# A change to a kernel

A Trainium2 kernel in Tile for eight cores. Each change is traced through the code before it is run; then its result is given, and at the end why.

## The inputs

From the reference program:

~~~python
kernel_name = 'mk_xattn_ffn_d1_seqx_r4_076a68'
~~~

The reference program's inputs, by name, type and shape, before any split over the cores:

~~~text
x: bfloat16 [4, 512, 1024]
ctx_4096: bfloat16 [4, 64, 1024]
L0_xattn_Wq: bfloat16 [1536, 1024]
L0_xattn_Wk: bfloat16 [384, 1024]
L0_xattn_Wv: bfloat16 [384, 1024]
L0_xattn_Wo: bfloat16 [1024, 1536]
L0_ffn_gate_w: bfloat16 [1024, 8]
L0_ffn_up_w: bfloat16 [1024, 2048]
L0_ffn_down_w: bfloat16 [2048, 1024]
L0_ffn_fc1_w: bfloat16 [1024, 512]
L0_ffn_fc2_w: bfloat16 [512, 1024]
L0_ffn_expert_w: bfloat16 [512, 512]
L0_ffn_ln_gamma: bfloat16 [1024]
L0_ffn_ln_beta: bfloat16 [1024]
~~~

## The kernel

This version passes the check below.

~~~python
from concourse import mybir
import concourse.bass as bass
from concourse.masks import make_identity
from concourse.replica_groups import get_cc_xor_peer_info
BF = mybir.dt.bfloat16
F32 = mybir.dt.float32
I32 = mybir.dt.int32
ALU = mybir.AluOpType
AF = mybir.ActivationFunctionType
POOL = mybir.EngineType.Pool
PE, SP = mybir.EngineType.PE, mybir.EngineType.SP
EPS = 1e-5
SCALE = 96.0 ** -0.5
ALL = [list(range(8))]
ARMS = 256
def input_shard_spec():
    return {
        "x": (("core_a", "core_b"), "hbm", None),
        "ctx_4096": (("core_a", "core_b"), None, None),
    }
def route(arm, xor):
    p = get_cc_xor_peer_info(arm.logical, xor, node_id_4=arm.node_id_4)
    return dict(pid=p.peer_pid, routing_id=p.peer_routing_id, dma_engine_mask=p.peer_dma_mask)
def kernel(tc, ins, outs):
    nc = tc.nc
    x, ctx = ins["x"], ins["ctx_4096"]
    Wq, Wk, Wv, Wo = (ins["L0_xattn_" + n] for n in ("Wq", "Wk", "Wv", "Wo"))
    gate_w, up_w, down_w, fc1_w, fc2_w, exp_w, gamma, beta = (
        ins["L0_ffn_" + n]
        for n in ("gate_w", "up_w", "down_w", "fc1_w", "fc2_w", "expert_w", "ln_gamma", "ln_beta")
    )
    out = outs[0]
    with (
        tc.sbuf_pool(name="w", bufs=1) as wp,
        tc.sbuf_pool(name="a", bufs=1) as ap,
        tc.sbuf_pool(name="t", bufs=2) as tp,
        tc.psum_pool(name="psb", bufs=2) as psb,
        tc.psum_pool(name="pss", bufs=4) as pss,
        tc.manual_schedule(engines={PE, SP}),
    ):
        wsrc = wp.tile([128, 512], BF, name="wsrc")
        nc.vector.memset(wsrc[:], 0.0)
        eps = wp.tile([128, 1], F32, name="eps")
        nc.vector.memset(eps[:], EPS)
        warm = pss.tile([128, 512], F32, name="sm")
        for _ in range(11):
            nc.tensor.matmul(warm[:], lhsT=wsrc[:, :128], rhs=wsrc[:], start=True, stop=True)
        wdst = wp.tile([128, 1], F32, name="wdst")
        nc.scalar.activation(wdst[:], eps[:], AF.Sqrt)
        xo = ap.tile([128, 2, 1024], BF, name="xo")
        for t in range(2):
            nc.sync.dma_start(out=xo[:, t, :], in_=x[0, t * 128 : t * 128 + 128, :])
        hT = ap.tile([128, 8, 320], BF, name="hT")
        nc.sync.dma_start_transpose(out=hT[:, :, 256:320], in_=ctx[0])
        def load_T(w, rows, name, tag=None, width=None, cuts=()):
            n = w.shape[1] // 128
            full = wp.tile([128, width or n * rows], BF, name=name, tag=tag or name)
            t = full[:, : n * rows].rearrange("p (k r) -> p k r", r=rows)
            wfull[name] = full
            for a, b in zip((0,) + cuts, cuts + (rows,)):
                nc.sync.dma_start_transpose(out=t[:, :, a:b], in_=w[a:b, :])
                marks.append(t[0:1, 0, b - 1 : b])
            return t
        def load_N(w, name, pieces=1, tag=None):
            n = w.shape[0] // 128
            t = wp.tile([128, n, w.shape[1]], BF, name=name, tag=tag or name)
            for i in range(pieces):
                a, b = i * n // pieces, (i + 1) * n // pieces
                nc.sync.dma_start(out=t[:, a:b, :], in_=w[a * 128 : b * 128, :].rearrange("(k p) n -> p k n", p=128))
            return t
        wfull, marks = {}, []
        WkT = load_T(Wk, 384, "WkT")
        WvT = load_T(Wv, 384, "WvT")
        WqT = load_T(Wq, 1536, "WqT", tag="bigA", width=16384, cuts=(384, 768))
        ident = wp.tile([128, 128], BF, name="ident")
        make_identity(nc, ident[:])
        ones = wp.tile([128, 128], BF, name="ones")
        nc.gpsimd.memset(ones[:], 1.0)
        V = nc.vector
        def rsqrt(var, r):
            nc.scalar.activation(r, var, AF.Sqrt, bias=eps[:, 0:1])
            V.reciprocal(r, r)
        def ln_stats(srcs):
            st = tp.tile([128, len(srcs), 6], F32, name="st")
            for i, s in enumerate(srcs):
                V.bn_stats(out=st[:, i, :], in_=s)
            mv = tp.tile([128, 2], F32, name="mv")
            V.bn_aggr(out=mv[:], in_=st[:].rearrange("p a b -> p (a b)"))
            r = tp.tile([128, 1], F32, name="r")
            rsqrt(mv[:, 1:2], r[:])
            return mv, r
        cnt = [0]
        def evac(o, i):
            cnt[0] += 1
            (nc.vector.tensor_copy if cnt[0] % 2 else nc.scalar.copy)(o, i)
        def ln(src):
            mv, r = ln_stats([src[:, :512], src[:, 512:]])
            xn = tp.tile([128, 1024], BF, name="xn")
            V.tensor_scalar(
                out=xn[:], in0=src, scalar1=mv[:, 0:1], scalar2=r[:, 0:1], op0=ALU.subtract, op1=ALU.mult
            )
            return xn
        def tr(xn, dst, cp=evac):
            for g in range(2):
                pt = pss.tile([128, 4, 128], BF, name="sm")
                for j in range(4):
                    nc.tensor.transpose(pt[:, j, :], xn[:, (4 * g + j) * 128 : (4 * g + j + 1) * 128], ident[:])
                cp(dst[:, 4 * g : 4 * g + 4, :], pt[:])
        for t in range(2):
            tr(ln(xo[:, t, :]), hT[:, :, t * 128 : (t + 1) * 128])
        PIECES = [(0, 0, 96, 0, 0), (0, 96, 32, 1, 0), (1, 0, 32, 1, 32), (1, 32, 32, 1, 64), (1, 64, 64, 2, 0),
                  (2, 0, 32, 2, 64), (2, 32, 32, 3, 0), (2, 64, 32, 3, 32), (2, 96, 32, 3, 64)]
        def proj96(WT, base, dst, n, w, dve):
            ps = pss.tile([128, 512], F32, name="sm")
            for k in range(8):
                nc.tensor.matmul(
                    ps[:, :n],
                    lhsT=WT[:, k, base + 128 * w : base + 128 * w + 128],
                    rhs=hT[:, k, 0:n],
                    start=(k == 0),
                    stop=(k == 7),
                )
            for tl, p0, c, h, d0 in PIECES:
                if tl == w:
                    (nc.vector.tensor_copy if h in dve else nc.scalar.copy)(dst[d0 : d0 + c, h, 0:n], ps[p0 : p0 + c, :n])
        kT = ap.tile([96, 4, 320], BF, name="kT")
        kO = ap.tile([96, 4, 320], BF, name="kO")
        vT = ap.tile([128, 2, 4, 97], BF, name="vT")
        vO = ap.tile([128, 2, 4, 97], BF, name="vO")
        vC = ap.tile([128, 4, 97], BF, name="vC")
        for w in range(3):
            proj96(WkT, 0, kT, 320, w, (0, 2))
        nc.gpsimd.memset(vT[:, :, :, 96:97], 1.0)
        nc.gpsimd.memset(vC[:], 0.0)
        for g in range(4):
            lo = 64 * (g % 2)
            nc.gpsimd.memset(vC[lo : lo + 64, g, 96:97], 1.0)
        for t in range(2):
            ps = pss.tile([128, 512], F32, name="sm")
            for k in range(8):
                nc.tensor.matmul(
                    ps[:, :384], lhsT=hT[:, k, t * 128 : (t + 1) * 128], rhs=WvT[:, k, :], start=(k == 0), stop=(k == 7)
                )
            evac(vT[:, t, :, 0:96], ps[:, :384].rearrange("p (h d) -> p h d", d=96))
        ps = pss.tile([128, 512], F32, name="sm")
        for k in range(8):
            for j in range(2):
                nc.tensor.matmul(
                    ps[64 * j : 64 * j + 64, :384],
                    lhsT=hT[:, k, 256:320],
                    rhs=WvT[:, k, :],
                    start=(k == 0),
                    stop=(k == 7),
                )
        for j in range(2):
            evac(
                vC[64 * j : 64 * j + 64, j::2, 0:96],
                ps[64 * j : 64 * j + 64, :384].rearrange("p (h d) -> p h d", d=96)[:, j::2, :],
            )
        for m in marks:
            nc.gpsimd.tensor_copy(kO[0:1, 0, 0:1], m[0:1])
        with tc.collective(replica_groups=ALL, shared_outs=[kO[:], vO[:]], sems=2, alternate_barrier_sems=True) as cc:
            for arm in tc.SwitchCoreId([POOL], n=ARMS):
                r = route(arm, 1)
                n = r["dma_engine_mask"].bit_count()
                cc.remote_dma(kO[:], kT[:], remote_sem=cc.sems[0], **r)
                cc.remote_dma(vO[:], vT[:], remote_sem=cc.sems[1], **r)
                cc.wait_inc(cc.sems[0], n, acquire=[kO[:]])
                cc.wait_inc(cc.sems[1], n, acquire=[vO[:]])
        wfull["WoT"] = wp.tile([128, 16384], BF, name="WoT", tag="bigB")
        WoT = wfull["WoT"][:, :12288].rearrange("p (k r) -> p k r", r=1024)
        nc.gpsimd.tensor_copy(WoT[0:1, 0, 0:1], kO[0:1, 0, 0:1])
        nc.gpsimd.tensor_copy(WoT[0:1, 0, 0:1], vO[0:1, 0, 0, 0:1])
        for a in (0, 512):
            nc.sync.dma_start_transpose(out=WoT[:, :, a : a + 512], in_=Wo[a : a + 512, :])
        nc.gpsimd.memset(wfull["WoT"][:, 12288:16384], 0.0)
        up = wp.tile([128, 8, 2048], BF, name="up")
        fc1 = wp.tile([128, 8, 512], BF, name="fc1")
        nc.sync.dma_start(out=fc1[:], in_=fc1_w[:, :].rearrange("(k p) n -> p k n", p=128))
        gw = load_N(gate_w, "gw")
        for i in range(2):
            nc.sync.dma_start(
                out=up[:, 4 * i : 4 * i + 4, :], in_=up_w[512 * i : 512 * i + 512, :].rearrange("(k p) n -> p k n", p=128)
            )
        ex = load_N(exp_w, "ex")
        fc2 = load_N(fc2_w, "fc2")
        gb = wp.tile([128, 2, 1024], BF, name="gb", tag="WvT")
        gam, bet = gb[:, 0, :], gb[:, 1, :]
        gs = {f: ap.tile([128, 1024 // f], BF, name="gs%d" % f) for f in (2, 4)}
        nc.sync.dma_start(out=gam, in_=gamma[:].unsqueeze(0).to_broadcast([128, 1024]))
        nc.sync.dma_start(out=bet, in_=beta[:].unsqueeze(0).to_broadcast([128, 1024]))
        for f, g in gs.items():
            n, w = 128 // f, 1024 // f
            for j in range(f):
                nc.sync.dma_start(
                    out=g[n * j : n * j + n, :], in_=gamma[w * j : w * j + w].unsqueeze(0).to_broadcast([n, w])
                )
        dn = load_N(down_w, "dn", 2, tag="bigA")
        qT = ap.tile([128, 16, 256], BF, name="qT")[0:96]
        oT = ap.tile([128, 12, 256], BF, name="oT")
        P, PT, OB = {}, {}, {}
        def Q(g, w):
            proj96(WqT, 384 * g, qT[:, 4 * g : 4 * g + 4, :], 256, w, ((0, 2), (0, 1, 2), range(4), range(4))[g])
        def S(g, t):
            if t % 2 == 0:
                P[g, t // 2] = tp.tile([128, 2, 1024], BF, name="P", bufs=6)
            src = kT if t < 2 else kO
            ps = psb.tile([128, 2, 512], F32, name="big")
            for j in range(2):
                nc.tensor.matmul(
                    ps[:, j, :],
                    lhsT=src[:, g, (t % 2) * 128 : (t % 2) * 128 + 128],
                    rhs=qT[:, 4 * g + 2 * j : 4 * g + 2 * j + 2, :],
                    start=True,
                    stop=True,
                )
            nc.scalar.activation(P[g, t // 2][:, t % 2, :], ps[:].rearrange("p a b -> p (a b)"), AF.Exp, scale=SCALE)
        def T(g0):
            pt = PT[g0] = PT[g0 + 1] = tp.tile([128, 1024], BF, name="pt")
            ps = psb.tile([128, 2, 512], F32, name="big")
            for j in range(2):
                for g in range(2):
                    nc.tensor.matmul(
                        ps[64 * g : 64 * g + 64, j, :],
                        lhsT=kT[:, g0 + g, 256:320],
                        rhs=qT[:, 4 * (g0 + g) + 2 * j : 4 * (g0 + g) + 2 * j + 2, :],
                        start=True,
                        stop=True,
                    )
            nc.scalar.activation(pt[:], ps[:].rearrange("p a b -> p (a b)"), AF.Exp, scale=SCALE)
        def AV(g, q):
            ps = pss.tile([128, 512], F32, name="sm")
            for h in range(4):
                c0 = h * 256 + q * 128
                o = ps[:, h * 97 : h * 97 + 97]
                for t in range(4):
                    vv = (vT if t < 2 else vO)[:, t % 2, g, :]
                    nc.tensor.matmul(
                        o, lhsT=P[g, t // 2][:, t % 2, c0 : c0 + 128], rhs=vv, start=(t == 0), stop=False
                    )
                nc.tensor.matmul(o, lhsT=PT[g][:, c0 : c0 + 128], rhs=vC[:, g, :], start=False, stop=True)
            pv = ps[:, 0:388].rearrange("p (h d) -> p h d", d=97)
            rc = tp.tile([128, 4, 1], F32, name="rc")
            nc.vector.reciprocal(rc[:], pv[:, :, 96:97])
            ob = OB[g, q] = tp.tile([128, 384], BF, name="ob", bufs=3)
            nc.vector.tensor_tensor(
                out=ob[:].rearrange("p (h d) -> p h d", d=96),
                in0=pv[:, :, 0:96],
                in1=rc[:].to_broadcast([128, 4, 96]),
                op=ALU.mult,
            )
        def OT(g, q):
            pt2 = pss.tile([128, 3, 128], BF, name="sm")
            for j in range(3):
                nc.tensor.transpose(pt2[:, j, :], OB[g, q][:, 128 * j : 128 * j + 128], ident[:])
            V.tensor_copy(oT[:, 3 * g : 3 * g + 3, q * 128 : q * 128 + 128], pt2[:])
        Q(0, 0), Q(0, 1), Q(0, 2)
        Q(1, 0), Q(1, 1), S(0, 0), Q(1, 2), S(0, 1)
        Q(2, 0), T(0), Q(2, 1), S(0, 2), Q(2, 2), S(0, 3)
        S(1, 0), S(1, 1), AV(0, 0), S(1, 2), AV(0, 1), OT(0, 0), S(1, 3), OT(0, 1)
        S(2, 0), Q(3, 0), S(2, 1), Q(3, 1), S(2, 2), Q(3, 2), S(2, 3), AV(1, 0), T(2), AV(1, 1)
        S(3, 0), OT(1, 0), S(3, 1), AV(2, 0), S(3, 2), OT(1, 1), S(3, 3), AV(2, 1), OT(2, 0), AV(3, 0), OT(2, 1), AV(3, 1)
        x1 = [tp.tile([128, 1024], F32, name="x1", tag="P", bufs=6) for _ in range(2)]
        nT = ap.tile([128, 8, 256], BF, name="nT", tag="hT")
        rwb = ap.tile([128, 256], F32, name="rwb")
        xn2 = [None, None]
        def wo(q, ps, n, cs):
            for c in cs:
                nc.tensor.matmul(
                    ps,
                    lhsT=oT[:, c, q * 128 : q * 128 + 128],
                    rhs=WoT[:, c, n * 512 : n * 512 + 512],
                    start=(c == 0),
                    stop=(c == 11),
                )
        st2 = [tp.tile([128, 2, 6], F32, name="st2") for _ in range(2)]
        def add_x(q, ps, n):
            cs = slice(n * 512, n * 512 + 512)
            V.tensor_tensor(out=x1[q][:, cs], in0=ps, in1=xo[:, q, cs], op=ALU.add)
            V.bn_stats(out=st2[q][:, n, :], in_=x1[q][:, cs])
        def ln2(q):
            mv = tp.tile([128, 2], F32, name="mv")
            V.bn_aggr(out=mv[:], in_=st2[q][:].rearrange("p a b -> p (a b)"))
            r = tp.tile([128, 1], F32, name="r")
            rsqrt(mv[:, 1:2], r[:])
            xn2[q] = tp.tile([128, 1024], BF, name="xn")
            V.tensor_scalar(
                out=xn2[q][:], in0=x1[q][:], scalar1=mv[:, 0:1], scalar2=r[:, 0:1], op0=ALU.subtract, op1=ALU.mult
            )
        def bank():
            return psb.tile([128, 2, 512], F32, name="big")[:, 0, :]
        pw = [bank(), bank()]
        wo(0, pw[0], 0, range(9))
        wo(0, pw[1], 1, range(3))
        OT(3, 0)
        wo(0, pw[1], 1, range(3, 6))
        wo(0, pw[0], 0, range(9, 12))
        add_x(0, pw[0], 0)
        OT(3, 1)
        wo(0, pw[1], 1, range(6, 12))
        add_x(0, pw[1], 1)
        ln2(0)
        pw = [bank(), bank()]
        for c in range(0, 8, 4):
            for n in range(2):
                wo(1, pw[n], n, range(c, c + 4))
        tr(xn2[0], nT[:, :, 0:128])
        for n in range(2):
            wo(1, pw[n], n, range(8, 12))
        for n in range(2):
            add_x(1, pw[n], n)
        ln2(1)
        ev = wfull["WoT"]
        GROUPS = [(0, 1), (128, 2), (192, 4), (224, 4)]
        sizes = [8192 // f for _, f in GROUPS]
        evs = [
            ev[:, sum(sizes[:i]) : sum(sizes[: i + 1])].rearrange("p (s c) -> p s c", s=8) for i in range(4)
        ]
        xe = wp.tile([128, 2, 4, 256], BF, name="xe", tag="WkT")
        xl, eo = xe[:, 0], xe[:, 1]
        xbc = ap.tile([128, 2048], BF, name="xbc", tag="qT")
        res = [xbc[:, sum(sizes[:i]) // 8 : sum(sizes[: i + 1]) // 8] for i in range(4)]
        pms = {}
        for f in (2, 4):
            n = 128 // f
            pms[f] = ap.tile([128, 128], F32, name="pm%d" % f)
            for i in range(f):
                for j in range(f):
                    nc.gpsimd.tensor_scalar(
                        out=pms[f][n * i : n * i + n, n * j : n * j + n],
                        in0=ident[n * i : n * i + n, n * i : n * i + n],
                        scalar1=1.0 / f,
                        scalar2=None,
                        op0=ALU.mult,
                    )
        def residual(i):
            r0, f = GROUPS[i]
            n, w, t, p = 128 // f, 1024 // f, r0 // 128, r0 % 128
            for j in range(f):
                nc.gpsimd.tensor_tensor(
                    out=res[i][n * j : n * j + n, :],
                    in0=x1[t][p : p + n, w * j : w * j + w],
                    in1=bet[p : p + n, w * j : w * j + w],
                    op=ALU.add,
                )
        def gate(q):
            rows = slice(q * 128, q * 128 + 128)
            ps = pss.tile([128, 512], F32, name="sm")
            for k in range(8):
                nc.tensor.matmul(ps[:, :8], lhsT=nT[:, k, rows], rhs=gw[:, k, :], start=(k == 0), stop=(k == 7))
            m8 = tp.tile([128, 8], F32, name="m8")
            V.max(out=m8[:], in_=ps[:, :8])
            rw = tp.tile([128, 1], F32, name="rw")
            V.tensor_tensor(out=rw[:], in0=m8[:, 0:1], in1=m8[:, 1:2], op=ALU.add)
            dg = tp.tile([128, 2, 128], BF, name="dg")
            V.tensor_scalar(out=dg[:, 0, :], in0=ident[:], scalar1=rw[:, 0:1], scalar2=None, op0=ALU.mult)
            V.scalar_tensor_tensor(
                out=dg[:, 1, :], in0=ident[:], scalar=rw[:, 0:1], in1=dg[:, 0, :], op0=ALU.mult, op1=ALU.subtract
            )
            return dg
        def lat1(q):
            rows = slice(q * 128, q * 128 + 128)
            ps = pss.tile([128, 4, 128], F32, name="sm")
            for m in range(4):
                for k in range(8):
                    nc.tensor.matmul(
                        ps[:, m, :],
                        lhsT=fc1[:, k, m * 128 : m * 128 + 128],
                        rhs=nT[:, k, rows],
                        start=(k == 0),
                        stop=(k == 7),
                    )
            nc.scalar.copy(xl[:, :, rows], ps[:])
        def lat2(q, dg):
            rows = slice(q * 128, q * 128 + 128)
            ps2 = pss.tile([128, 512], F32, name="sm")
            for j in range(2):
                nc.tensor.matmul(ps2[:, :128], lhsT=ones[:], rhs=dg[:, j, :], start=(j == 0), stop=(j == 1))
            nc.scalar.copy(rwb[:, rows], ps2[:, :128])
            ps = pss.tile([128, 4, 128], F32, name="sm")
            for m in range(4):
                for k in range(4):
                    nc.tensor.matmul(
                        ps[:, m, :],
                        lhsT=ex[:, k, m * 128 : m * 128 + 128],
                        rhs=xl[:, k, rows],
                        start=(k == 0),
                        stop=(k == 3),
                    )
            V.tensor_tensor(
                out=eo[:, :, rows],
                in0=ps[:],
                in1=rwb[:, rows].unsqueeze(1).to_broadcast([128, 4, 128]),
                op=ALU.mult,
            )
        def upj(q, h, i4):
            rows = slice(q * 128, q * 128 + 128)
            ps = pss.tile([128, 4, 128], F32, name="sm")
            for i in range(4):
                for k in range(8):
                    nc.tensor.matmul(
                        ps[:, i, :],
                        lhsT=up[:, k, (4 * i4 + i) * 128 : (4 * i4 + i + 1) * 128],
                        rhs=nT[:, k, rows],
                        start=(k == 0),
                        stop=(k == 7),
                    )
            r = tp.tile([128, 4, 128], BF, name="relu")
            nc.scalar.activation(r[:], ps[:], AF.Relu)
            V.tensor_tensor(out=h[:, 4 * i4 : 4 * i4 + 4, :], in0=r[:], in1=r[:], op=ALU.mult)
        def out_rows(i):
            r0, f = GROUPS[i]
            n, w, t, p = 128 // f, 1024 // f, r0 // 128, r0 % 128
            halves = 2 if f == 1 else 1
            w2 = 512 if f == 1 else w
            st = tp.tile([128, 2, 6], F32, name="st")
            pp = []
            for b in range(halves):
                ps = pss.tile([128, 512], F32, name="sm")
                for m in range(20):
                    l, wt = (eo[:, m, r0 : r0 + n], fc2[:, m, :]) if m < 4 else (h[t][:, m - 4, p : p + n], dn[:, m - 4, :])
                    for j in range(f):
                        nc.tensor.matmul(
                            ps[n * j : n * j + n, :w2],
                            lhsT=l,
                            rhs=wt[:, (b + j) * w2 : (b + j + 1) * w2],
                            start=(m == 0),
                            stop=(m == 19),
                            **({"tile_position": (0, n * j)} if f == 4 else {}),
                        )
                V.bn_stats(out=st[:, b, :], in_=ps[:, :w2])
                pp.append(ps)
            return st, pp, w2
        def finish(i, st, pp, w2):
            f = GROUPS[i][1]
            mv = tp.tile([128, 3], F32, name="mv3")
            V.bn_aggr(out=mv[:, 0:2], in_=st[:, 0 : len(pp), :].rearrange("p a b -> p (a b)"))
            var, mean, gm = mv[:, 1:2], mv[:, 0:1], gam
            if f > 1:
                gm = gs[f]
                V.scalar_tensor_tensor(out=var, in0=mean, scalar=mean, in1=var, op0=ALU.mult, op1=ALU.add)
                V.tensor_scalar(out=mv[:, 2:3], in0=mean, scalar1=-1.0, scalar2=None, op0=ALU.mult)
                pc = pss.tile([128, 512], F32, name="sm")
                nc.tensor.matmul(pc[:, 0:3], lhsT=pms[f][:], rhs=mv[:], start=True, stop=True)
                d = tp.tile([128, 4], F32, name="d")
                V.tensor_copy(d[:, 0:3], pc[:, 0:3])
                V.scalar_tensor_tensor(
                    out=d[:, 3:4], in0=d[:, 0:1], scalar=d[:, 2:3], in1=d[:, 1:2], op0=ALU.mult, op1=ALU.add
                )
                mean, var = d[:, 0:1], d[:, 3:4]
            r = tp.tile([128, 1], F32, name="r")
            t1 = []
            for b, ps in enumerate(pp):
                z = tp.tile([128, 512], BF, name="z")
                V.scalar_tensor_tensor(
                    out=z[:, :w2], in0=ps[:, :w2], scalar=mean, in1=gm[:, b * w2 : b * w2 + w2], op0=ALU.subtract, op1=ALU.mult
                )
                t1.append(z)
            rsqrt(var, r[:])
            for b, z in enumerate(t1):
                cs = slice(b * w2, b * w2 + w2)
                V.scalar_tensor_tensor(
                    out=evs[i][:, 0, cs], in0=z[:, :w2], scalar=r[:, 0:1], in1=res[i][:, cs], op0=ALU.mult, op1=ALU.add
                )
        def send(cc, i):
            view = evs[i]
            for arm in tc.SwitchCoreId([POOL], n=ARMS):
                rank = arm.logical % 8
                if rank:
                    cc.remote_dma(view[:, rank, :], view[:, 0, :], remote_sem=cc.sems[i], **route(arm, rank))
                else:
                    if i == 0:
                        cc.wait_entry_barrier(synchronizes=[ev[:]])
                    total = sum(route(arm, s)["dma_engine_mask"].bit_count() for s in range(1, 8))
                    cc.wait_inc(cc.sems[i], total, acquire=[view[:, 1:8, :]])
        dst = out[:, :, :].rearrange("b (hh r) c -> r (b hh) c", hh=2)
        def store(i):
            r0, f = GROUPS[i]
            n, w = 128 // f, 1024 // f
            for j in range(f):
                (nc.scalar if i == 3 and j % 2 else nc.sync).dma_start(
                    out=dst[r0 : r0 + n, :, w * j : w * j + w], in_=evs[i][n * j : n * j + n]
                )
        h = [tp.tile([128, 16, 128], BF, name="h", tag="P", bufs=6) for _ in range(2)]
        residual(0)
        for i in range(1, 4):
            residual(i)
        with tc.collective(replica_groups=ALL, shared_outs=[ev[:]], sems=4, alternate_barrier_sems=True) as cc:
            dg = gate(0)
            lat1(0), upj(0, h[0], 0), upj(0, h[0], 1)
            tr(xn2[1], nT[:, :, 128:256])
            lat2(0, dg)
            upj(0, h[0], 2), upj(0, h[0], 3)
            dg = gate(1)
            lat1(1)
            y = out_rows(0)
            upj(1, h[1], 0)
            finish(0, *y)
            send(cc, 0), store(0)
            lat2(1, dg)
            for i4 in range(1, 4):
                upj(1, h[1], i4)
            for i in range(1, 4):
                finish(i, *out_rows(i))
                send(cc, i), store(i)
~~~

## The check

Each version is built for the chip and then run in the instruction-level simulator with its race detector on. The run must end, and the outputs must be finite and agree with the reference within bounds. A version can fail by a data race, a semaphore race, a deadlock, NaN or inf, wrong values, a read of memory that it has not written, or a refusal by the build. The simulator fills memory that was never written with NaN and refuses most reads of bytes that still belong to an earlier tile. Tile gives a tile its slot at its first write; tiles of one tag take their slots in the order in which the code first writes them, while other ready work may be reordered; a deadlock over slots is found when the kernel is built. The race detector takes semaphore waits and drains, with what follows from them, as order. Queue order serves between TensorE's matmuls and transposes, except in the row-tile case below; on another engine it does not order a compute instruction's write after an earlier compute instruction's read, whatever the distance. It also counts as data races, when nothing orders them, two engines on one PSUM bank and 32-partition quadrant, reads included; two matmuls from different row tiles of one tiling mode into one bank and quadrant; and two Pool instructions in which different Q7 cores both read or both write the same 16 partitions, the cores being counted from each operand's start partition. A wait on an engine's compute instruction covers its earlier compute instructions. Most reads of SBUF or PSUM bytes last written under another tensor's name are refused, padding included.

## Change 1, to the kernel above

~~~diff
--- before.py
+++ after.py
@@ -13,6 +13,7 @@
 SCALE = 96.0 ** -0.5
 ALL = [list(range(8))]
 ARMS = 256
+SAFE_LO, SAFE_HI = 1e-30, 1e30
 def input_shard_spec():
     return {
         "x": (("core_a", "core_b"), "hbm", None),
@@ -74,6 +75,8 @@
         WqT = load_T(Wq, 1536, "WqT", tag="bigA", width=16384, cuts=(384, 768))
         ident = wp.tile([128, 128], BF, name="ident")
         make_identity(nc, ident[:])
+        onef = wp.tile([128, 1], F32, name="onef")
+        nc.vector.memset(onef[:], 1.0)
         ones = wp.tile([128, 128], BF, name="ones")
         nc.gpsimd.memset(ones[:], 1.0)
         V = nc.vector
@@ -198,6 +201,7 @@
         dn = load_N(down_w, "dn", 2, tag="bigA")
         qT = ap.tile([128, 16, 256], BF, name="qT")[0:96]
         oT = ap.tile([128, 12, 256], BF, name="oT")
+        rcs = ap.tile([128, 32], F32, name="rcs")
         P, PT, OB = {}, {}, {}
         def Q(g, w):
             proj96(WqT, 384 * g, qT[:, 4 * g : 4 * g + 4, :], 256, w, ((0, 2), (0, 1, 2), range(4), range(4))[g])
@@ -240,13 +244,13 @@
                     )
                 nc.tensor.matmul(o, lhsT=PT[g][:, c0 : c0 + 128], rhs=vC[:, g, :], start=False, stop=True)
             pv = ps[:, 0:388].rearrange("p (h d) -> p h d", d=97)
-            rc = tp.tile([128, 4, 1], F32, name="rc")
-            nc.vector.reciprocal(rc[:], pv[:, :, 96:97])
+            rc = rcs[:, 8 * g + 4 * q : 8 * g + 4 * q + 4].unsqueeze(2)
+            nc.vector.reciprocal(rc, pv[:, :, 96:97])
             ob = OB[g, q] = tp.tile([128, 384], BF, name="ob", bufs=3)
             nc.vector.tensor_tensor(
                 out=ob[:].rearrange("p (h d) -> p h d", d=96),
                 in0=pv[:, :, 0:96],
-                in1=rc[:].to_broadcast([128, 4, 96]),
+                in1=rc.to_broadcast([128, 4, 96]),
                 op=ALU.mult,
             )
         def OT(g, q):
@@ -260,6 +264,54 @@
         S(1, 0), S(1, 1), AV(0, 0), S(1, 2), AV(0, 1), OT(0, 0), S(1, 3), OT(0, 1)
         S(2, 0), Q(3, 0), S(2, 1), Q(3, 1), S(2, 2), Q(3, 2), S(2, 3), AV(1, 0), T(2), AV(1, 1)
         S(3, 0), OT(1, 0), S(3, 1), AV(2, 0), S(3, 2), OT(1, 1), S(3, 3), AV(2, 1), OT(2, 0), AV(3, 0), OT(2, 1), AV(3, 1)
+        okm = ap.tile([128, 2, 32], F32, name="okm")
+        bad = ap.tile([1, 1], I32, name="bad")
+        def guard():
+            V.tensor_scalar(out=okm[:, 0, :], in0=rcs[:], scalar1=SAFE_LO, scalar2=None, op0=ALU.is_gt)
+            V.scalar_tensor_tensor(
+                out=okm[:, 1, :], in0=rcs[:], scalar=SAFE_HI, in1=okm[:, 0, :], op0=ALU.is_lt, op1=ALU.mult
+            )
+        def guard_sum():
+            ps = pss.tile([128, 512], F32, name="sm")
+            nc.tensor.matmul(ps[0:1, 0:32], lhsT=onef[:], rhs=okm[:, 1, :], start=True, stop=True)
+            n = tp.tile([1, 1], F32, name="nok")
+            V.tensor_reduce(out=n[:], in_=ps[0:1, 0:32], axis=mybir.AxisListType.X, op=ALU.add)
+            V.tensor_scalar(out=bad[:], in0=n[:], scalar1=4095.5, scalar2=None, op0=ALU.is_lt)
+        def exact_attention():
+            for g in range(4):
+                for q in range(2):
+                    ob = OB[g, q] = tp.tile([128, 384], BF, name="ob", bufs=3)
+                    for h in range(4):
+                        ps = psb.tile([128, 2, 512], F32, name="big")
+                        ql = qT[:, 4 * g + h, q * 128 : q * 128 + 128]
+                        nc.tensor.matmul(ps[:, 0, :320], lhsT=ql, rhs=kT[:, g, :], start=True, stop=True)
+                        nc.tensor.matmul(ps[:, 1, :256], lhsT=ql, rhs=kO[:, g, 0:256], start=True, stop=True)
+                        mx = tp.tile([128, 3], F32, name="mx")
+                        V.tensor_reduce(out=mx[:, 0:1], in_=ps[:, 0, :320], axis=mybir.AxisListType.X, op=ALU.max)
+                        V.tensor_reduce(out=mx[:, 1:2], in_=ps[:, 1, :256], axis=mybir.AxisListType.X, op=ALU.max)
+                        V.tensor_tensor(out=mx[:, 2:3], in0=mx[:, 0:1], in1=mx[:, 1:2], op=ALU.max)
+                        V.tensor_scalar(out=mx[:, 2:3], in0=mx[:, 2:3], scalar1=-SCALE, scalar2=None, op0=ALU.mult)
+                        pf = tp.tile([128, 2048], BF, name="pf", tag="P", bufs=6)
+                        p, pT = pf[:, 0:640], pf[:, 640:1280].rearrange("p (t q) -> p t q", t=5)
+                        c = 256 + 64 * (g % 2)
+                        V.memset(p[:, 256:384], 0.0)
+                        for o, i in ((p[:, 0:256], ps[:, 0, :256]), (p[:, c : c + 64], ps[:, 0, 256:320]), (p[:, 384:640], ps[:, 1, :256])):
+                            nc.scalar.activation(o, i, AF.Exp, bias=mx[:, 2:3], scale=SCALE)
+                        for t0, n in ((0, 3), (3, 2)):
+                            pt = pss.tile([128, 4, 128], BF, name="sm")
+                            for t in range(n):
+                                nc.tensor.transpose(pt[:, t, :], p[:, (t0 + t) * 128 : (t0 + t + 1) * 128], ident[:])
+                            V.tensor_copy(pT[:, t0 : t0 + n, :], pt[:, 0:n, :])
+                        po = pss.tile([128, 512], F32, name="sm")
+                        vs = (vT[:, 0, g, :], vT[:, 1, g, :], vC[:, g, :], vO[:, 0, g, :], vO[:, 1, g, :])
+                        for t, v in enumerate(vs):
+                            nc.tensor.matmul(po[:, :97], lhsT=pT[:, t, :], rhs=v, start=(t == 0), stop=(t == 4))
+                        rc = tp.tile([128, 1], F32, name="rc1")
+                        V.reciprocal(rc[:], po[:, 96:97])
+                        V.tensor_scalar(
+                            out=ob[:, 96 * h : 96 * h + 96], in0=po[:, 0:96], scalar1=rc[:, 0:1], scalar2=None, op0=ALU.mult
+                        )
+                    OT(g, q)
         x1 = [tp.tile([128, 1024], F32, name="x1", tag="P", bufs=6) for _ in range(2)]
         nT = ap.tile([128, 8, 256], BF, name="nT", tag="hT")
         rwb = ap.tile([128, 256], F32, name="rwb")
@@ -290,23 +342,30 @@
         def bank():
             return psb.tile([128, 2, 512], F32, name="big")[:, 0, :]
         pw = [bank(), bank()]
+        guard()
         wo(0, pw[0], 0, range(9))
         wo(0, pw[1], 1, range(3))
         OT(3, 0)
+        guard_sum()
         wo(0, pw[1], 1, range(3, 6))
         wo(0, pw[0], 0, range(9, 12))
-        add_x(0, pw[0], 0)
         OT(3, 1)
         wo(0, pw[1], 1, range(6, 12))
-        add_x(0, pw[1], 1)
+        flag = nc.values_load(bad[:], min_val=0, max_val=1)
+        with tc.If(flag == 1):
+            exact_attention()
+            for n in range(2):
+                wo(0, pw[n], n, range(12))
+        for n in range(2):
+            add_x(0, pw[n], n)
         ln2(0)
         pw = [bank(), bank()]
-        for c in range(0, 8, 4):
+        for c in range(0, 10, 5):
             for n in range(2):
-                wo(1, pw[n], n, range(c, c + 4))
+                wo(1, pw[n], n, range(c, c + 5))
         tr(xn2[0], nT[:, :, 0:128])
         for n in range(2):
-            wo(1, pw[n], n, range(8, 12))
+            wo(1, pw[n], n, range(10, 12))
         for n in range(2):
             add_x(1, pw[n], n)
         ln2(1)
~~~

### Trace

1. The diff, hunk by hunk.
   - Constants `SAFE_LO, SAFE_HI`.
   - `onef`, an fp32 [128,1] tile, memset on VectorE.
   - `rcs`, fp32 [128,32], 128 bytes per partition.
   - `AV`: the tag `rc` goes; reciprocals land in `rcs[:, 8g+4q : 8g+4q+4]`.
   - New `okm`, `bad`, `guard`, `guard_sum` (one `sm` PSUM tile, tag `nok`) and `exact_attention` (tags `ob`, `big`, `mx`, `P`, `sm`, `rc1`).
   - The `pw` section: `guard()` and `guard_sum()` are inserted, both `add_x(0, ...)` move below a new `tc.If`, and the If recomputes `wo(0, pw[n], n, range(12))`.
   - The q = 1 split of `wo` becomes 0-4, 5-9, 10-11.

2. Indices of `rcs`. (g,q) = (0,0) writes columns 0-3, (0,1) 4-7, (1,1) 12-15, (3,1) 28-31. All 32 columns are written by the eight `AV` calls, and all eight stand before `guard()`, so `okm[:, 0, :]` and `okm[:, 1, :]` are computed from written bytes. `okm[:, 1, :]` is fully written before the matmul. Closed by `AV(2, 1), OT(2, 0), AV(3, 0), OT(2, 1), AV(3, 1)`.

3. The sum. `lhsT=onef[:]` is [128,1] and `rhs=okm[:, 1, :]` is [128,32], both fp32, so the output is `ps[0:1, 0:32]`, on partition 0. Every good entry counts 1: 128 × 32 = 4096. The test `n < 4095.5` gives 0 when all are good and 1 otherwise. `bad` is I32, written whole in its single element before `values_load`. Memory is legal: matmul writes PSUM, VectorE takes one PSUM input. The constant agrees with the count.

4. Space in bytes per partition, with small tiles rounded to 32.
   - Weights pool: bigA, bigB, `up` 98304; `WkT`, `WvT` 12288; `wsrc`, `ident`, `ones` 1536; `fc1` 8192; `ex` 4096; `fc2` 8192; `gw` 128; `eps`, `wdst` 64. Sum 132800.
   - Pool `a`: `xo` 4096, hT 5120, `kT` and `kO` 5120, the three v tiles 3936, `gs` 1536, `qT` 8192, `oT` 6144, `rwb` 1024, `pm` 1024. Sum 36192.
   - Pool `t`: P 24576, `pt` 4096, `ob` 2304, `xn` 4096, `relu` 2048, `z` 2048, `dg` 1024, small tags about 704. Sum 40896.
   - Old total 209888. New: 32 + 128 + 256 + 32 + 3 × 64 − 64 = 576, giving 210464. The Trainium skill's SBUF page leaves about 208 KiB, 212992, usable. It fits by about 2.5 KB.

5. PSUM slots at the If. `psb` has `bufs=2`, and the tag `big` is [128, 2, 512] fp32, 4096 bytes, two banks. `pss` has four one-bank slots, so all eight banks are taken.
   - `bank()` returns `psb.tile([128, 2, 512], F32, name="big")[:, 0, :]`, so each call takes a whole `big` slot.
   - `pw = [bank(), bank()]` therefore needs both `big` slots. Their first writes are `wo(0, pw[0], 0, range(9))` and `wo(0, pw[1], 1, range(3))`, both before the If. The earlier `big` tiles, the last ones `S(3, 2)` and `S(3, 3)`, are released after their Exp.

6. When do the two slots come back? In the version before, `add_x(0, pw[0], 0)` and `add_x(0, pw[1], 1)` were the last reads, and the next `big` tiles were written only afterwards. Now the last reads are
   `for n in range(2): add_x(0, pw[n], n)`,
   below the If, and inside the If `wo(0, pw[n], n, range(12))` writes the same two tiles again, after `exact_attention()`.

7. What does `exact_attention` ask for in between? First trip, g = 0, q = 0, h = 0: `ps = psb.tile([128, 2, 512], F32, name="big")`, first written by `nc.tensor.matmul(ps[:, 0, :320], ...)`. This is the third live tile of a tag with two slots. It has to wait for `pw[0]` or `pw[1]` to be released. A release depends on all accessors of the tile, and these include the `wo` in the If and `add_x` after the If.
   - PE is under `tc.manual_schedule(engines={PE, SP})`, so PE's instructions stay as written: the score matmul precedes the repeated `wo`. `add_x` cannot pass the If either, since a Tile If is scheduled as one unit, and it needs the `wo` results.
   - So the score matmul waits for a slot; the slot waits for `add_x`; `add_x` waits for the If; the If contains the score matmul. That is a cycle.

8. Could the flag being 0 at run time rescue it? Slots are assigned for both paths when the kernel is built, whatever the flag's value, and the body of the If is traced unconditionally. No line gives `big` a third buffer: `tc.psum_pool(name="psb", bufs=2)`. The cycle stands on every schedule.

9. Remaining places, tags in the If. `ob` has three buffers: earlier `OB[3, 0]` and `OB[3, 1]` are consumed by `OT(3, 0)` and `OT(3, 1)` before the If, and each new `ob` is consumed by its `OT(g, q)`. `P`: the eight P tiles end with the last `AV`, and `x1` is now first written after the If, so `pf` finds slots. `sm`: two transpose tiles, `po` and `pt2`, each consumed in turn. None of these holds a slot across the If.

10. Reads in the recomputation. `p[:, 256:384]` is memset, then 64 of its columns are filled; `ps[:, 0, :320]` and `ps[:, 1, :256]` are exactly what the max and Exp read; `vC` carries zeros on the other half. The 5 transposes split 3 + 2 cover columns 0-639. Nothing unwritten is read there.

11. The q = 1 split. `range(0, 10, 5)` gives c = 0-4 and 5-9, then 10-11: each of 12 chunks once, with start at 0 and stop at 11. `oT` for q = 1 is complete after `OT(3, 1)`, so chunks 8 and 9 may be read earlier.

12. Weighing. The guard arithmetic, the space and the operands hold. The finding is the `big` tag: both slots are held by `pw` across the If, whose body needs a third one before the instructions that would free either. This is certain, and it is met when the kernel is built, before any simulation. The forecast is a deadlock over slots reported by the build.

Verdict before the run: it deadlocks (chance of passing: 3 in 100).

### Result

The version deadlocked.

~~~text
concourse.bass_interp.DeadlockException: Deadlock detected!
Tile big_1868 (needed by I-1869, InstMatmult from kernel.py::287) is waiting for a slot of tag 'big' (without tag= or offset=, a tile's tag is its name) of pool 'psb' (bufs=2); all of that tag's slots are held by big_1809, big_1810.
Tile pf_2068 (needed by I-2069, InstMemset from kernel.py::297) is waiting for a slot of tag 'P' of pool 't' (bufs=6); all of that tag's slots are held by pf_1876, pf_1907, pf_1938, pf_1969, pf_2006, pf_2037.
If the tiles on a line above must be live at the same time, raise bufs= for their tag or give some of them another tag.
Core 0, ins I-1870, InstMatmult from kernel.py::288 deadlocked waiting for instruction I-1869, InstMatmult from kernel.py::287 to start in instruction I-1870
Core 0, ins I-1872, InstTensorReduce from kernel.py::290 deadlocked waiting for instruction I-1870, InstMatmult from kernel.py::288 to complete in instruction I-1872
Core 0, ins I-1872, InstTensorReduce from kernel.py::290 deadlocked waiting for instruction I-1869, InstMatmult from kernel.py::287 to complete in instruction I-1872
Core 0, ins I-1873, InstTensorReduce from kernel.py::291 deadlocked waiting for instruction I-1870, InstMatmult from kernel.py::288 to complete in instruction I-1873
Core 0, ins I-1873, InstTensorReduce from kernel.py::291 deadlocked waiting for instruction I-1872, InstTensorReduce from kernel.py::290 to start in instruction I-1873
Core 0, ins I-1874, InstTensorTensor from kernel.py::292 deadlocked waiting for instruction I-1872, InstTensorReduce from kernel.py::290 to complete in instruction I-1874
Core 0, ins I-1874, InstTensorTensor from kernel.py::292 deadlocked waiting for instruction I-1873, InstTensorReduce from kernel.py::291 to complete in instruction I-1874
Core 0, ins I-1875, InstTensorScalarPtr from kernel.py::293 deadlocked waiting for instruction I-1874, InstTensorTensor from kernel.py::292 to complete in instruction I-1875
[cut]
~~~

## Trying a fix

Step 7 found it: big_1868, needed by the score matmul at kernel.py::287, lacks a slot; big_1809 and big_1810 are pw's. The pf_2068 line follows from the stalled chain. One tile's two banks can hold pw, leaving a slot.

~~~diff
--- before.py
+++ after.py
@@ -342,5 +342,6 @@
         def bank():
             return psb.tile([128, 2, 512], F32, name="big")[:, 0, :]
-        pw = [bank(), bank()]
+        pw2 = psb.tile([128, 2, 512], F32, name="big")
+        pw = [pw2[:, 0, :], pw2[:, 1, :]]
         guard()
         wo(0, pw[0], 0, range(9))
~~~

Across the If, pw now holds one of two big slots, and every score tile can take the other, which its Exp releases before the next head's matmuls. PSUM stays at eight banks, and the halves are separate banks. The later pair needs both slots, but add_x(0, ...) frees pw without it. The pf tiles then drain in turn. The remaining risk is a fault in the flag load or the If that the deadlock hid. Chance of passing: 77 in 100.

The patched version passed the check.

The pass confirms that the cycle over `big` was the fault and that no second one showed in the check; the patched version was not run on a chip. The patch cures the fault: every computation of the change stays. Inside `exact_attention` one `big` slot is left, so two heads' score tiles cannot be live together. Whether the run entered the If is not shown, so its body is not proven by execution.

## Why change 1 failed

The rule, from the message and the code: a tag has only `bufs` slots, and a tile holds its slot until its last accessor, even when only half of the tile is used.

Before the change nothing asked for a `big` tile between the first `wo` into `pw` and its `add_x`; the next `bank()` calls were first written after those reads, which needed no later slot.

On a chip. The build stops while the instructions are being ordered, so no program exists and nothing reaches a chip.

The trace in hindsight. Steps 5 to 7 decided the verdict, and they hold.

The result settles step 8: the build stops, so the run-time flag has no part. Step 9 found no `P` tile held across the If, and the `pf_2068` line does not contradict that, since its holders are `pf` tiles of the same body.

The pass of the patched version supports steps 2 and 11. Of step 3 it supports the operands but does not test the count, because a wrong flag would only choose the other path to the same outputs. It supports step 10 only if the body of the If executed in that pass, which is not shown.

To carry over. When code is put between the first write and the last access of pool tiles, count those tiles as holding their slots through all of it, and check that no tile inside it needs a slot of the same tag beyond `bufs`.
